# A change to a kernel

A Trainium2 kernel in Tile for eight cores. Each change is traced through the code before it is run; then its result is given, and at the end why.

## The inputs

From the reference program:

~~~python
kernel_name = 'mk_early_fusion_d1_tok_img1024_r4_3e199c'
~~~

The reference program's inputs, by name, type and shape, before any split over the cores:

~~~text
x: bfloat16 [32, 3, 96, 96]
txt: bfloat16 [32, 128, 256]
L0_tok_W_lin: bfloat16 [256, 768]
L0_tok_b_lin: bfloat16 [256]
L0_tok_class_token: bfloat16 [1, 1, 256]
L0_tok_position_embeddings: bfloat16 [1, 37, 256]
L0_attn_Wq: bfloat16 [256, 256]
L0_attn_bq: bfloat16 [256]
L0_attn_Wk: bfloat16 [256, 256]
L0_attn_bk: bfloat16 [256]
L0_attn_Wv: bfloat16 [256, 256]
L0_attn_bv: bfloat16 [256]
L0_attn_Wp: bfloat16 [256, 256]
L0_attn_bp: bfloat16 [256]
L0_ffn_norm_weight: bfloat16 [256]
L0_ffn_router_w: bfloat16 [8, 256]
L0_ffn_router_b: bfloat16 [8]
L0_ffn_fc1_w: bfloat16 [8, 1024, 256]
L0_ffn_fc1_b: bfloat16 [8, 1024]
L0_ffn_fc2_w: bfloat16 [8, 256, 1024]
L0_ffn_fc2_b: bfloat16 [8, 256]
~~~

## The kernel

This version passes the check below. Parts that the changes do not touch are left out, as marked.

~~~python
import ml_dtypes
import numpy as np
from concourse import bass, mybir
from concourse.kernels.custom_comms.operand import get_peer_info
from concourse.libnrt import ArmIdentity
from concourse.kernels.custom_comms.mesh import (
    tile_mesh_allgather_device,
    tile_mesh_alltoall_device,
)
DBG = False
dt = mybir.dt
BF, F32, F16 = dt.bfloat16, dt.float32, dt.float16
ACT = mybir.ActivationFunctionType
ALU = mybir.AluOpType
AX = mybir.AxisListType
RG = [list(range(8))]
NEG = -1e30
CAP = 660
SLOT = 64
NI = [128, 128, 101, 128, 128, 101]
STEPS = [8.0, 0.5, 2.0**-5, 2.0**-9, 2.0**-13, 2.0**-17]
def input_shard_spec():
    s = ("core_a", "core_b", "hbm")
    return {
        "x": (s, None, None, None),
        "txt": (s, None, None),
        "L0_ffn_fc1_w": (s, None, None),
        "L0_ffn_fc1_b": (s, None),
        "L0_ffn_fc2_w": (s, None, None),
    }
def get_mask(src, dst):
    return get_peer_info(src, dst).peer_dma_mask
def _key_pos():
    k = np.arange(126)
    return 4 * (k // 3) + k % 3
class _Pack:
    def __init__(self):
        self.cols, self.parts, self.n = {}, [], 0
    def add(self, name, a):
        full = np.zeros((128, a.shape[1]), np.float32)
        full[: a.shape[0]] = a
        self.cols[name] = (self.n, a.shape[0], a.shape[1])
        self.parts.append(full)
        self.n += a.shape[1]
    def array(self, np_dt):
        return np.concatenate(self.parts, 1).astype(np_dt)
def _constants():
# ... lines 48 to 56 left out
    mb[:, 100:124] = np.tile(dblk, (4, 1))
# ... lines 58 to 87 left out
    cb.add("id4", np.tile(np.eye(32), (4, 4)))
# ... lines 89 to 99 left out
    ch.add("iota", np.tile(np.arange(SLOT) + 1.0, (128, 1)))
# ... lines 101 to 126 left out
def kernel(tc, ins, outs):
    nc = tc.nc
    out = outs[0]
    V, A, G, T, SP = nc.vector, nc.scalar, nc.gpsimd, nc.tensor, nc.sync
# ... lines 131 to 136 left out
    def ti(b):
        return 3 * (b // 2) + b % 2
    def im(i):
        return 3 * i + 2
    def dbg(name, ap):
        if DBG:
            d = nc.dram_tensor("dbg_" + name, list(ap.shape), ap.dtype)
            SP.dma_start(out=d[:], in_=ap)
    import contextlib
    st = contextlib.ExitStack()
    with st:
        P = st.enter_context(tc.sbuf_pool(name="main", bufs=1))
        W = st.enter_context(tc.sbuf_pool(name="work", bufs=3))
        early = contextlib.ExitStack()
        EP = early.enter_context(tc.sbuf_pool(name="early", bufs=1))
        def tile(shape, d, name):
            return P.tile(shape, d, name=name)
        def etile(shape, d, name):
            return EP.tile(shape, d, name=name)
        def wtile(shape, d, tag, bufs=None):
            ctr[0] += 1
            kw = {} if bufs is None else {"bufs": bufs}
            return W.tile(shape, d, name=f"{tag}_{ctr[0]}", tag=tag, **kw)
        xh = etile([96, 2, 3, 192], BF, "xh")
        def load_x(eng, b):
            src = ins["x"][b].rearrange("c (h two) w -> h c (two w)", two=2)
            eng.dma_start(out=xh[(b % 2) * 48 : (b % 2) * 48 + 48, b // 2], in_=src)
        wl = etile([128, 2, 768], BF, "wl")
        cat = tile([128, ca.n], BF, "cat")
        cbt = tile([128, cb.n], BF, "cbt")
        cft = tile([128, cf.n], F32, "cft")
        cht = tile([128, ch.n], F16, "cht")
        txt = tile([128, 4, 256], BF, "txt")
        wq, wk, wv, wp = [tile([128, 2, 256], BF, n) for n in ("wq", "wk", "wv", "wp")]
        def load_w(eng, t, n):
            eng.dma_start(out=t[:], in_=ins["L0_attn_" + n][:].rearrange("(k p) d -> p k d", p=128))
        A.dma_start(out=wl[:], in_=ins["L0_tok_W_lin"][:].rearrange("(k p) f -> p k f", p=128))
        load_x(SP, 0)
        load_x(SP, 1)
        A.dma_start(out=cat[:], in_=d_ca[:])
        load_x(SP, 2)
        load_x(A, 3)
        SP.dma_start(out=txt[:], in_=ins["txt"][:].rearrange("b t d -> t b d"))
        A.preload_act_table_set("natural_log_exp_and_others")
        load_w(SP, wk, "Wk")
        load_w(SP, wq, "Wq")
        def CB(name):
            p_, t_ = (ca, cat) if name in ca.cols else (cb, cbt)
            o, p, n = p_.cols[name]
            return t_[0:p, o : o + n]
        def CH(name):
            o, p, n = ch.cols[name]
            return cht[0:p, o : o + n]
        def CF(name):
            o, p, n = cf.cols[name]
            return cft[0:p, o : o + n]
        ident = CB("ident")
        ones = CB("ones")
        mnegs = tile([128, 4, 4, 32], BF, "mnegs")
        mneg = [mnegs[:, i] for i in range(4)]
        mnegi = tile([128, 4, 4, 32], BF, "mnegi")
        pos = tile([128, 256], BF, "pos")
        wrm = etile([128, 512], BF, "wrm")
        V.memset(wrm[:], 0.0)
        V.memset(pos[:], 0.0)
        clsb = tile([2, 256], BF, "clsb")
        vec = tile([8, 128], BF, "vec")
        for b2 in range(2):
            G.dma_start(out=pos[64 * b2 : 64 * b2 + 37, :], in_=ins["L0_tok_position_embeddings"][0])
        for i, n in enumerate(("L0_attn_bq", "L0_attn_bk", "L0_attn_bv", "L0_ffn_norm_weight")):
            G.dma_start(out=vec[2 * i : 2 * i + 2, :], in_=ins[n][:].rearrange("(k p) -> k p", k=2))
        G.dma_start(out=clsb[0:1, :], in_=ins["L0_tok_class_token"][0])
        G.dma_start(out=clsb[1:2, :], in_=ins["L0_tok_b_lin"][:].unsqueeze(0))
        SP.dma_start(out=cft[:], in_=d_cf[:])
        load_w(SP, wv, "Wv")
        load_w(SP, wp, "Wp")
        SP.dma_start(out=cbt[:], in_=d_cb[:])
        bp = tile([1, 256], BF, "bp")
        SP.dma_start(out=bp[:], in_=ins["L0_attn_bp"][:].unsqueeze(0))
        w1n = etile([128, 8, 256], BF, "w1n")
        SP.dma_start(out=w1n[:], in_=ins["L0_ffn_fc1_w"][0].rearrange("(k p) h -> p k h", p=128))
        w2n = etile([128, 2, 1024], BF, "w2n")
        SP.dma_start(out=w2n[:], in_=ins["L0_ffn_fc2_w"][0].rearrange("(k p) f -> p k f", p=128))
        rw = tile([8, 256], BF, "rw")
        SP.dma_start(out=rw[:], in_=ins["L0_ffn_router_w"][:])
        nwb = etile([128, 256], BF, "nwb")
        SP.dma_start(out=nwb[:], in_=ins["L0_ffn_norm_weight"][:].unsqueeze(0).to_broadcast([128, 256]))
        rb = tile([1, 8], BF, "rb")
        SP.dma_start(out=rb[:], in_=ins["L0_ffn_router_b"][:].unsqueeze(0))
        SP.dma_start(out=cht[:], in_=d_ch[:])
        b2t = tile([8, 256], BF, "b2")
        SP.dma_start(out=b2t[:], in_=ins["L0_ffn_fc2_b"][:])
        xnT = tile([128, 2, 4, 168], BF, "xnT")
        xkT = tile([128, 2, 4, 126], BF, "xkT")
        XT = [etile([96, 8, 128], BF, f"XT{i}") for i in range(2)]
        for i in range(2):
            V.memset(XT[i][:], 0.0)
        V.memset(xnT[:, :, :, 165:168], 0.0)
        WT = etile([96, 8, 256], BF, "WT")
        himg = tile([128, 2, 256], F32, "himg")
        xn = tile([128, 6, 256], BF, "xn")
        mv = tile([128, 6, 2], F32, "mv")
        V.memset(mv[:], 1.0)
        rstd = tile([128, 6], F32, "rstd")
        vecT = tile([128, 8], F32, "vecT")
        bqs = tile([128, 2], F32, "bqs")
        bvT = tile([128, 2], BF, "bvT")
        bkm = tile([128, 2], F32, "bkm")
        bke = tile([128, 2], F32, "bke")
        nmr = tile([128, 6], F32, "nmr")
        wrT = tile([128, 2, 8], BF, "wrT")
        bpr = tile([128, 256], F32, "bpr")
        res = tile([128, 6, 256], F32, "res")
        qT = tile([128, 2, 4, 168], BF, "qT")
        kEO = tile([128, 2, 2, 4, 126], BF, "kEO")
        kE, kO = kEO[:, 0], kEO[:, 1]
        kI = tile([128, 2, 4, 2, 32], BF, "kI")
        vA = tile([128, 4, 16, 17], BF, "vA")
        vI = tile([128, 2, 8, 2, 17], BF, "vI")
        G.memset(vA[:, :, :, 16:17], 1.0)
        G.memset(mnegs[:], 0.0)
        G.memset(mnegi[:], 0.0)
        PTi = tile([128, 4, 4, 64], BF, "PTi")
        G.memset(PTi[:, :, :, 37:64], 1.0)
        yn = tile([128, 6, 256], BF, "yn")
        G.memset(yn[:, 2:6:3, :], 0.0)
        yT = tile([128, 2, 6, 128], BF, "yT")
        h2 = tile([128, 6, 256], F32, "h2")
        xn2 = tile([128, 6, 256], BF, "xn2")
        G.memset(xn2[96:128, 2:6:3, :], 0.0)
        xn2T = tile([128, 2, 6, 128], BF, "xn2T")
        G.memset(xn2T[:, :, 2:6:3, :], 0.0)
        w1o = tile([128, 2, 1024], BF, "w1o")
        w2o = tile([128, 8, 256], BF, "w2o")
        W1 = tile([128, 8, 2048], BF, "W1")
        W2 = tile([128, 8, 2048], BF, "W2")
        mv2 = tile([128, 6, 2], F32, "mv2")
        V.memset(mv2[:], 1.0)
        r2 = tile([128, 6], F32, "r2")
        nm2 = tile([128, 6], F32, "nm2")
        def onehot(zs):
            Gt = wtile([128, 3, 2, SLOT], BF, "G", bufs=3)
            V.tensor_tensor(
                Gt[:],
                CH("iota").unsqueeze(1).unsqueeze(1).to_broadcast([128, 3, 2, SLOT]),
                zs.unsqueeze(3).to_broadcast([128, 3, 2, SLOT]),
                op=ALU.is_equal,
            )
            return Gt
        with tc.psum_pool(name="ps", bufs=3) as PS:
            nxt = [0]
            def ps(d=F32, tag=None):
                ctr[0] += 1
                if tag is None:
                    nxt[0] = (nxt[0] + 1) % 8
                    tag = "ABABABAB"[nxt[0]] + "00112233"[nxt[0]]
                return PS.tile([128, 512 if d == F32 else 1024], d, name=f"ps{ctr[0]}", tag=tag, bufs=1)
            t = ps()
            for i in range(9):
                T.matmul(t[:], wrm[:, 0:128], wrm[:], start=True, stop=True)
            def src_of(i):
                return (txt[:, 2 * (i // 3) + i % 3, :], 128) if i % 3 < 2 else (himg[0:101, i // 3, :], 101)
            def ln_stats(i, src, n, mvt):
                s6 = wtile([128, 6], F32, "s6", bufs=6)
                V.bn_stats(s6[0:n, :], src)
                return lambda: V.bn_aggr(mvt[0:n, i, :], s6[0:n, :])
            def part(a, sl):
                return a.rearrange("p (h i) -> p h i", i=3)[:, :, sl]
            def ln_eps(sl):
                V.tensor_scalar(part(rstd[:], sl), part(mv[:, :, 1], sl), 1e-5, None, op0=ALU.add)
            def ln_exp(sl):
                A.activation(part(rstd[:], sl), part(rstd[:], sl), ACT.Ln)
                A.activation(part(rstd[:], sl), part(rstd[:], sl), ACT.Exp, scale=-0.5)
            def ln_shift(sl):
                V.scalar_tensor_tensor(
                    part(nmr[:], sl), part(mv[:, :, 0], sl), -1.0, part(rstd[:], sl), op0=ALU.mult, op1=ALU.mult
                )
            def stats(i):
                a, n = src_of(i)
                return ln_stats(i, a, n, mv)
            def apply_v(i):
                a, n = src_of(i)
                V.tensor_scalar(
                    xn[0:n, i, :], a, mv[0:n, i, 0:1], rstd[0:n, i : i + 1], op0=ALU.subtract, op1=ALU.mult
                )
            def apply_a(i):
                a, n = src_of(i)
                A.activation(
                    xn[0:n, i, :], a, ACT.Identity, bias=nmr[0:n, i : i + 1], scale=rstd[0:n, i : i + 1]
                )
            wlr = etile([128, 2, 8, 3, 32], BF, "wlr")
            xr = etile([96, 2, 6, 3, 2, 16], BF, "xr")
            def wl_transpose(g):
                t = ps(BF)
                tv = t[0:96, :].rearrange("p (y d) -> p y d", y=4)
                for y in range(4):
                    for k in range(2):
                        T.transpose(
                            tv[:, y, 128 * k : 128 * k + 128],
                            wlr[:, k, 4 * g + y].rearrange("p c m -> p (c m)"),
                            ident,
                        )
                return tv
            def x_transpose(i):
                t = ps(BF)
                tv = t[0:96, 0:576].rearrange("p (w m) -> p w m", w=6)
                for w in range(6):
                    T.transpose(tv[:, w, :], xr[:, i, w].rearrange("p c y m -> p (c y m)"), ident[0:96, 0:96])
                return tv
            def x_evac(copy, i, b2, tv):
                copy(
                    XT[i][:, :, 64 * b2 + 1 : 64 * b2 + 37].rearrange("p y (h w) -> p w h y", w=6),
                    tv[:, :, 48 * b2 : 48 * b2 + 48].rearrange("p w (h y) -> p w h y", y=8),
                )
            def embed(i, lo, t):
                for y in range(lo, lo + 4):
                    T.matmul(t[0:101, 0:256], XT[i][:, y, 0:101], WT[:, y, :], start=(y == 0), stop=False)
                if lo:
                    T.matmul(t[0:101, 0:256], ident[0:101, 0:101], pos[0:101, :], start=False, stop=False)
            def embed_cls(i, t):
                T.matmul(t[0:101, 0:256], CB("sel"), clsb[:], start=False, stop=True)
            def embed_out(i, t):
                A.copy(himg[0:101, i, :], t[0:101, 0:256])
            def xn_transpose(i):
                t = ps(BF)
                n = NI[i]
                for c in range(2):
                    T.transpose(t[:, c * 128 : c * 128 + n], xn[0:n, i, c * 128 : c * 128 + 128], ident[0:n, 0:n])
                return t[:, 0:256].rearrange("p (c m) -> p c m", c=2)
            def text_evac(copy, i, t):
                copy(xnT[:, :, 2 * (i // 3) + i % 3, 37:165], t)
            def image_evac(copy, i, t):
                b0 = 2 * (i // 3)
                copy(xnT[:, :, b0 : b0 + 2, 0:37], t.rearrange("p c (b m) -> p c b m", b=2)[:, :, :, 0:37])
            def dummies(n):
                t = ps()
                for _ in range(n):
                    T.matmul(t[:], wrm[:, 0:128], wrm[:], start=True, stop=True)
# ... lines 375 to 412 left out
                def evac():
                    if on_act:
                        A.activation(dst, tv, ACT.Identity, bias=bqs[:, cc : cc + 1], scale=0.25)
                    else:
                        V.tensor_scalar(dst, tv, 0.25, bqs[:, cc : cc + 1], op0=ALU.mult, op1=ALU.add)
                return evac
            TX, IM = slice(0, 2), slice(2, 3)
            bk = vecT[:, 2:4]
            nw = vecT[:, 6:8]
            with tc.manual_schedule(engines={mybir.EngineType.PE, mybir.EngineType.DVE, mybir.EngineType.Activation}):
# ... lines 423 to 468 left out
                f()
                V.tensor_tensor(bkm[:], bk, CF("me")[:, 1:2].to_broadcast([128, 2]), op=ALU.mult)
                V.tensor_tensor(bke[:], bk, CF("me")[:, 0:1].to_broadcast([128, 2]), op=ALU.mult)
                ln_eps(IM)
                tt = {i: xn_transpose(i) for i in (0, 4, 1, 3)}
# ... lines 474 to 496 left out
                    xnT[:, :, :, 0:36].rearrange("p c b (a r) -> p (c b) a r", r=4)[:, :, :, 0:3],
                )
                V.tensor_copy(xkT[:, :, :, 27:28], xnT[:, :, :, 36:37])
                k0 = project_k(0)
                project_q(0, 0, 37, False)()
                project_q(1, 0, 37, False)()
                k0(1)
                k0(0)
                project_k(1)(0)
                project_k(1)(1)
                V.tensor_copy(bvT[:], vecT[:, 4:6])
            def values(bs):
                for b in bs:
                    t = ps(tag=f"B{b}")
                    for k in range(2):
                        T.matmul(t[0:126, 0:256], xkT[:, k, b, :], wv[:, k, :], start=(k == 0), stop=(k == 1))
                    A.copy(vA[0:126, b, :, 0:16], t[0:126, 0:256].rearrange("p (h d) -> p h d", h=16))
            def image_values():
                t = ps(tag="B0")
                for i in range(2):
                    for b2 in range(2):
                        for par in range(2):
                            q0 = 64 * b2 + 32 * par
                            for k in range(2):
                                T.matmul(
                                    t[q0 : q0 + 32, 256 * i : 256 * i + 256],
                                    xkT[:, k, 2 * i + b2, 0:32],
                                    wv[:, k, :],
                                    start=(k == 0),
                                    stop=(k == 1),
                                    skip_group_check=True,
                                )
                tv = t[:].rearrange("p (i h e d) -> p (i h) e d", i=2, h=8, e=2)
                for par in range(2):
                    A.activation(
                        vI[:, :, :, par, 0:16].rearrange("p i h d -> p (i h) d"),
                        tv[:, :, par, :],
                        ACT.Copy,
                        scale=CF("mp")[:, par : par + 1],
                    )
            def folded_bias():
                t = ps(tag="B1")
                T.matmul(t[:, 0:256], ones[0:1, :], bp[:], start=True, stop=False)
                for k in range(2):
                    T.matmul(
                        t[:, 0:256], bvT[:, k : k + 1].to_broadcast([128, 128]), wp[:, k, :], start=False, stop=(k == 1)
                    )
                A.copy(bpr[:], t[:, 0:256])
                for i in range(6):
                    s, n = src_of(i)
                    G.tensor_tensor(res[0:n, i, :], s, bpr[0:n, :], op=ALU.add)
            def scale_weights():
                for g in range(2):
                    k = slice(4 * g, 4 * g + 4)
                    G.tensor_tensor(w1f[:], w1n[:, k], nwb[:].unsqueeze(1).to_broadcast([128, 4, 256]), op=ALU.mult)
                    G.tensor_tensor(w1n[:, k], w1f[:], w1f[:, :, 255:256].to_broadcast([128, 4, 256]), op=ALU.subtract)
            w1f = etile([128, 4, 256], F32, "w1f")
            def prepare_w1(c, tag):
                t = ps(BF, tag=tag)
                for f in range(8):
                    T.transpose(t[:, 128 * f : 128 * f + 128], w1n[:, f, c * 128 : c * 128 + 128], ident)
                V.tensor_copy(w1o[:, c, :], t[:])
                if c == 1:
                    SP.dma_start(out=w1o[127:128, 1, :], in_=ins["L0_ffn_fc1_b"][:])
                    tile_mesh_allgather_device(
                        tc, W1[:], w1o[:].rearrange("p a b -> p (a b)"), "R p f -> S p R f", replica_groups=RG
                    )
            def prepare_router():
                t = ps(BF, tag="A1")
                for k in range(2):
                    T.transpose(t[:, 8 * k : 8 * k + 8], rw[:, 128 * k : 128 * k + 128], ident[0:8, 0:8])
                for k in range(2):
                    V.tensor_scalar(wrT[:, k, :], t[:, 8 * k : 8 * k + 8], nw[:, k : k + 1], None, op0=ALU.mult)
            def prepare_w2(g, tag, copy):
                t = ps(BF, tag=tag)
                for f in range(4):
                    for c in range(2):
                        T.transpose(
                            t[:, (2 * f + c) * 128 : (2 * f + c) * 128 + 128],
                            w2n[:, c, (4 * g + f) * 128 : (4 * g + f) * 128 + 128],
                            ident,
                        )
                copy(w2o[:, 4 * g : 4 * g + 4, :], t[:].rearrange("p (f h) -> p f h", f=4))
            def khalf(par):
                return kE if par == 0 else kO
            IMG = 4
            mTs = {}
            tiles_of = {0: [0], 1: [1], 2: [3], 3: [4], IMG: [2, 5]}
            def s_group(u, S, grp):
                for j in grp:
                    S[j] = ps(tag=f"A{j}")
                    if u == IMG:
                        r = slice(32 * j, 32 * j + 28)
                        T.matmul(
                            S[j][0:101, 0:224].rearrange("p (s k) -> p s k", s=8),
                            CB("maskqi")[r, :],
                            ident[r, r].unsqueeze(1).to_broadcast([28, 8, 28]),
                            start=True,
                            stop=False,
                            skip_group_check=True,
                        )
                if u != IMG:
                    for c in range(2):
                        for j in grp:
                            r = slice(32 * j, 32 * j + 32)
                            T.matmul(
                                S[j][:, 252 * c : 252 * c + 252].rearrange("p (e k) -> p e k", e=2),
                                qT[r, c, u, 37:165],
                                kEO[r, :, c, u, :],
                                start=(c == 0),
                                stop=False,
                                skip_group_check=True,
                            )
                    for j in grp:
                        r4 = slice(32 * j, 32 * j + 4)
                        T.matmul(
                            S[j][:, 0:504].rearrange("p (s k) -> p s k", s=4)[:, :, 52:126],
                            CB("stairl")[r4, :],
                            CB("ind")[r4, 52:126].unsqueeze(1).to_broadcast([4, 4, 74]),
                            start=False,
                            stop=False,
                            skip_group_check=True,
                        )
                    for t_ in range(4):
                        for j in grp:
                            r = slice(32 * j, 32 * j + 32)
                            k0 = 28 + 24 * t_
                            T.matmul(
                                S[j][:, 0:504].rearrange("p (s k) -> p s k", s=4)[:, :, k0 : k0 + 24],
                                CB("band")[r, 96 - 32 * t_ : 224 - 32 * t_],
                                CB("mband")[r, 100:124].unsqueeze(1).to_broadcast([32, 4, 24]),
                                start=False,
                                stop=(t_ == 3),
                                skip_group_check=True,
                            )
                else:
                    for b in range(4):
                        i, b2 = b // 2, b % 2
                        for c in range(2):
                            for j in grp:
                                r = slice(32 * j, 32 * j + 32)
                                o = 56 * (2 * i + c)
                                T.matmul(
# ... lines 640 to 646 left out
            def s_max(u, grp):
                S = Ss[u]
# ... lines 649 to 666 left out
            def scores(u, grp):
                s_group(u, Ss.setdefault(u, [None] * 4), grp)
# ... lines 669 to 684 left out
            def normalise(y, o, dst, n):
                yv = y[o, 0:272].rearrange("p (h d) -> p h d", h=16)
                rc = wtile([128, 16], F32, "rc")
                V.reciprocal(rc[o, :], yv[:, :, 16])
                V.tensor_tensor(
                    dst.rearrange("p (h d) -> p h d", h=16),
                    yv[:, :, 0:16],
                    rc[o, :].unsqueeze(2).to_broadcast([n, 16, 16]),
                    op=ALU.mult,
                )
            STs = {}
            def st_group(u, grp):
                ST = STs.setdefault(u, {})
                mT = mTs[u]
                for j in grp:
                    ST[j] = ps(tag=f"B{j}")
                    if u == IMG:
                        r = slice(32 * j, 32 * j + 32)
                        T.matmul(
                            ST[j][:, 0:148].rearrange("p (x q) -> p x q", x=4),
                            CB("id4")[r, :],
                            CB("maskti")[r, :].unsqueeze(1).to_broadcast([32, 4, 37]),
                            start=True,
                            stop=False,
                            skip_group_check=True,
                        )
                if u != IMG:
                    for s in range(4):
                        for j in grp:
                            r = slice(32 * j, 32 * j + 32)
                            T.matmul(
                                ST[j][0:126, 128 * s : 128 * s + 128],
# ... lines 717 to 722 left out
                    for t_ in range(4):
                        for j in grp:
                            r = slice(32 * j, 32 * j + 32)
                            T.matmul(
                                ST[j][0:126, :].rearrange("p (s q) -> p s q", s=4)[:, :, 32 * t_ : 32 * t_ + 32],
                                CB("mband")[r, 72 - 24 * t_ : 198 - 24 * t_],
                                ident[r, r].unsqueeze(1).to_broadcast([32, 4, 32]),
                                start=False,
                                stop=False,
                                skip_group_check=True,
                            )
                    for s in range(4):
                        for j in grp:
                            r8 = slice(32 * j, 32 * j + 8)
                            T.matmul(
                                ST[j][0:126, 128 * s : 128 * s + 128],
# ... lines 739 to 745 left out
                for b in range(4):
                    i, b2 = b // 2, b % 2
                    for c in range(2):
                        for j in grp:
                            r = slice(32 * j, 32 * j + 32)
                            o = 37 * (2 * i + c)
                            T.matmul(
# ... lines 753 to 759 left out
                for b2 in range(2):
                    for j in grp:
                        r2_ = slice(32 * j, 32 * j + 2)
                        T.matmul(
                            ST[j][64 * b2 : 64 * b2 + 64, 0:148].rearrange("p (x q) -> p x q", x=4),
# ... lines 765 to 770 left out
            def st_exp(u, grp=(0, 1, 2, 3)):
                PT, ST = PTs[u], STs[u]
                for j in grp:
                    if u != IMG:
                        A.activation(PT[0:126, j], ST[j][0:126, :].rearrange("p (s q) -> p s q", s=4), ACT.Exp)
                    else:
                        A.activation(
                            PT[:, j, :, 0:37], ST[j][:, 0:148].rearrange("p (s q) -> p s q", s=4), ACT.Exp
                        )
            def weights_of(u, grp):
                if u not in PTs:
                    PTs[u] = PTi if u == IMG else wtile([128, 4, 4, 128], BF, "PT", bufs=3)
                st_group(u, grp)
            def mix(u, tags, halves=(0, 1)):
                PT = PTs[u]
                if u != IMG:
                    y = ps(tag=tags[0])
                    yv = y[:, 0:272].rearrange("p (h d) -> p h d", h=16)
                    for j in range(4):
                        for s in range(4):
                            hd = (s // 2) * 8 + 2 * j + s % 2
                            T.matmul(yv[:, hd, :], PT[0:126, j, s, :], vA[0:126, u, hd, :], start=True, stop=True)
                    normalise(y, slice(0, 128), yn[:, ti(u), :], 128)
                    return
                for i in halves:
                    y = ps(tag=tags[i])
                    for b2 in range(2):
                        r = slice(64 * b2, 64 * b2 + 64)
                        for j in range(4):
                            for c in range(2):
                                h0 = 17 * (8 * c + 2 * j)
                                T.matmul(
                                    y[r, h0 : h0 + 34],
                                    PT[r, j, 2 * i + c, :],
                                    vI[r, i, 4 * c + j].rearrange("p e d -> p (e d)"),
                                    start=True,
                                    stop=True,
                                )
                    normalise(y, slice(0, 101), yn[0:101, im(i), :], 101)
            def rows_T(u, copy, tag="A1"):
                tl = tiles_of[u]
                t = ps(BF, tag=tag)
                for x_, i in enumerate(tl):
                    n = NI[i]
                    for c in range(2):
                        o = 256 * x_ + 128 * c
                        T.transpose(t[:, o : o + n], yn[0:n, i, c * 128 : c * 128 + 128], ident[0:n, 0:n])
                for x_, i in enumerate(tl):
                    n = NI[i]
                    copy(
                        yT[:, :, i, 0:n],
                        t[:, 256 * x_ : 256 * x_ + 256].rearrange("p (c m) -> p c m", c=2)[:, :, 0:n],
                    )
            def rstd_of(u):
                tl = tiles_of[u]
                if u == IMG:
                    return r2[0:101, 2:6:3], mv2[0:101, 2:6:3, 1]
                return r2[:, tl[0] : tl[0] + 1], mv2[:, tl[0], 1:2]
            def project_rows(u, tag="A2"):
                tl = tiles_of[u]
                t = ps(tag=tag)
                for x_, i in enumerate(tl):
                    n = NI[i]
                    for c in range(2):
                        T.matmul(
                            t[0:n, 256 * x_ : 256 * x_ + 256], yT[:, c, i, 0:n], wp[:, c, :], start=(c == 0), stop=(c == 1)
                        )
                for x_, i in enumerate(tl):
                    n = NI[i]
                    V.tensor_tensor(h2[0:n, i, :], t[0:n, 256 * x_ : 256 * x_ + 256], res[0:n, i, :], op=ALU.add)
            def stats_rows(u):
                tl = tiles_of[u]
                for i in tl:
                    n = NI[i]
                    ln_stats(i, h2[0:n, i, :], n, mv2)()
                rv, vv = rstd_of(u)
                V.tensor_scalar(rv, vv, 1.0 + 1e-5, 1e-10, op0=ALU.mult, op1=ALU.add)
            def late_stats(tl):
                fs = [ln_stats(i, h2[0 : NI[i], i, :], NI[i], mv2) for i in tl]
                for f in fs:
                    f()
            def late_eps():
                V.tensor_scalar(r2[:, 2:6], mv2[:, 2:6, 1], 1.0 + 1e-5, 1e-10, op0=ALU.mult, op1=ALU.add)
            def late_rstd(sl):
                A.activation(r2[:, sl], r2[:, sl], ACT.Ln)
                A.activation(r2[:, sl], r2[:, sl], ACT.Exp, scale=-0.5)
            def rstd_rows(u):
                rv, vv = rstd_of(u)
                A.activation(rv, rv, ACT.Ln)
                A.activation(rv, rv, ACT.Exp, scale=-0.5)
            def normalise_rows(tl, on_act=False):
                for i in tl:
                    n = NI[i]
                    mean, r = mv2[0:n, i, 0:1], r2[0:n, i : i + 1]
                    if on_act:
                        V.scalar_tensor_tensor(nm2[0:n, i : i + 1], mean, -1.0, r, op0=ALU.mult, op1=ALU.mult)
                        A.activation(
                            xn2[0:n, i, :], h2[0:n, i, :], ACT.Identity, bias=nm2[0:n, i : i + 1], scale=r
                        )
                    else:
                        V.tensor_scalar(xn2[0:n, i, :], h2[0:n, i, :], mean, r, op0=ALU.subtract, op1=ALU.mult)
            def rows2_T(u, copy=A.copy, tag="A3"):
                tl = tiles_of[u]
                t = ps(BF, tag=tag)
                for x_, i in enumerate(tl):
                    n = NI[i]
                    for c in range(2):
                        o = 256 * x_ + 128 * c
                        T.transpose(t[:, o : o + n], xn2[0:n, i, c * 128 : c * 128 + 128], ident[0:n, 0:n])
                for x_, i in enumerate(tl):
                    n = NI[i]
                    copy(
                        xn2T[:, :, i, 0:n],
                        t[:, 256 * x_ : 256 * x_ + 256].rearrange("p (c m) -> p c m", c=2)[:, :, 0:n],
                    )
            order = [0, 1, IMG, 2, 3]
            ALL = (0, 1, 2, 3)
            G.tensor_copy(
                mnegs[:, 0:4, :, 4:8], CB("stair").unsqueeze(1).unsqueeze(1).to_broadcast([128, 4, 4, 4])
            )
            for e in range(2):
                G.tensor_copy(
                    kI[:, :, :, e, :].rearrange("p c b k -> p (c b) k"),
                    kEO[:, e, :, :, 0:32].rearrange("p c b k -> p (c b) k"),
                )
            G.tensor_copy(
                vI[:, :, :, :, 16].rearrange("p i h e -> p (i h) e"),
                CF("mp").unsqueeze(1).to_broadcast([128, 16, 2]),
            )
            ET = mybir.EngineType
            with tc.manual_schedule(engines={ET.PE, ET.DVE, ET.Activation}):
                o = order
                scores(o[0], ALL)
                s_max(o[0], ALL)
                values((0, 1, 2, 3))
                image_values()
                folded_bias()
                scale_weights()
                max_rows(o[0], tag="B2")
                scores(o[1], ALL)
                s_max(o[1], ALL)
                weights_of(o[0], ALL)
                prepare_w2(1, "A2", V.tensor_copy)
                prepare_router()
                st_exp(o[0])
                max_rows(o[1], tag="B0")
                prepare_w2(0, "A0", A.copy)
                tile_mesh_allgather_device(
                    tc, W2[:], w2o[:].rearrange("p a b -> p (a b)"), "R p f -> S p R f", replica_groups=RG
                )
                weights_of(o[1], ALL)
                st_exp(o[1])
                scores(o[2], ALL)
                s_max(o[2], ALL)
                mix(o[0], ("B1",))
                mix(o[1], ("B2",))
                scores(o[3], ALL)
                s_max(o[3], ALL)
                max_rows(o[2], tag="B0")
                rows_T(o[0], A.copy, tag="B3")
                weights_of(o[2], ALL)
                st_exp(o[2])
                project_rows(o[0], tag="B0")
                stats_rows(o[0])
                scores(o[4], ALL)
                s_max(o[4], ALL)
                rows_T(o[1], A.copy, tag="B2")
                max_rows(o[3], tag="B0")
                weights_of(o[3], ALL)
                st_exp(o[3], (0,))
                max_rows(o[4], tag="A3")
                prepare_w1(0, "A0")
                project_rows(o[1], tag="A2")
                prepare_w1(1, "A1")
                st_exp(o[3], (1, 2, 3))
                weights_of(o[4], ALL)
                stats_rows(o[1])
                st_exp(o[4], (0, 1))
                rstd_rows(o[0])
                rstd_rows(o[1])
                st_exp(o[4], (2, 3))
                mix(o[2], ("A3", "A1"))
                mix(o[3], ("A2",))
                rows_T(o[2], A.copy, tag="A0")
                mix(o[4], ("B0",))
                rows_T(o[3], A.copy, tag="A3")
                project_rows(o[2], tag="A1")
                rows_T(o[4], A.copy, tag="B1")
                project_rows(o[3], tag="A2")
                normalise_rows((0, 1), on_act=True)
                late_stats((2, 5))
                project_rows(o[4], tag="B2")
                late_stats((3, 4))
                late_eps()
                late_rstd(slice(2, 6))
                rows2_T(o[0], tag="A0")
                rows2_T(o[1], tag="A3")
                normalise_rows((3,), on_act=True)
                normalise_rows((2, 5, 4))
                L = ps(tag="B0")
                Lv = L[:, 0:48].rearrange("p (i e) -> p i e", i=6)
                def logits(u):
                    for i in tiles_of[u]:
                        T.matmul(Lv[:, i, :], ones[0:1, :], rb[:], start=True, stop=False)
                        for c in range(2):
                            T.matmul(Lv[:, i, :], xn2T[:, c, i, :], wrT[:, c, :], start=False, stop=(c == 1))
                for u in o[:2]:
                    logits(u)
                rows2_T(o[2], tag="A1", copy=V.tensor_copy)
                rows2_T(o[3], tag="B3")
                rows2_T(o[4], tag="A2")
                for u in o[2:]:
                    logits(u)
            early.close()
            late = st.enter_context(tc.sbuf_pool(name="late", bufs=1, reuse_waits="tile"))
            with tc.manual_schedule(engines={ET.PE, ET.DVE, ET.Activation}):
                mx = tile([128, 6], F32, "mx")
                V.tensor_reduce(mx[:], Lv, axis=AX.X, op=ALU.max)
                sh = tile([128, 6, 8], F32, "sh")
                V.tensor_tensor(sh[:], Lv, mx[:].unsqueeze(2).to_broadcast([128, 6, 8]), op=ALU.subtract)
                ex = tile([128, 6, 8], F32, "ex")
                A.activation(ex[:], sh[:], ACT.Exp)
                sm = tile([128, 6], F32, "sm")
                V.tensor_reduce(sm[:], ex[:], axis=AX.X, op=ALU.add)
                ls = tile([128, 6], F32, "ls")
                A.activation(ls[:], sm[:], ACT.Ln)
                lp0 = tile([128, 6, 8], F32, "lp0")
                V.tensor_tensor(lp0[:], sh[:], ls[:].unsqueeze(2).to_broadcast([128, 6, 8]), op=ALU.subtract)
                lp = tile([128, 6, 8], F32, "lp")
                V.scalar_tensor_tensor(
                    lp[:], lp0[:], -104.0, CF("junk").unsqueeze(2).to_broadcast([128, 6, 8]), op0=ALU.max, op1=ALU.add
                )
                lpr = late.tile([128, 6, 8, 16], F32, name="lpr")
                for g, copy in ((0, V.tensor_copy), (1, A.copy)):
                    copy(
                        lpr[:, 3 * g : 3 * g + 3].rearrange("p i e r -> p (i e) r"),
                        lp[:, 3 * g : 3 * g + 3].rearrange("p i e -> p (i e)").unsqueeze(2).to_broadcast([128, 24, 16]),
                    )
                snd = late.tile([128, CAP], F32, name="snd")
                ts = [ps() for _ in range(3)]
                for x_, i in enumerate((0, 1, 3, 4, 2, 5)):
                    T.transpose(
                        ts[x_ // 2][:, 128 * (x_ % 2) : 128 * (x_ % 2) + 128],
                        lpr[:, i].rearrange("p e r -> p (e r)"),
                        CF("identf"),
                    )
                V.tensor_copy(snd[:, 0:256], ts[0][:, 0:256])
                A.copy(snd[:, 256:512], ts[1][:, 0:256])
                V.tensor_copy(
                    snd[:, 512:660].rearrange("p (a m) -> p a m", a=4),
                    ts[2][:, 0:256].rearrange("p (a m) -> p a m", a=4)[:, :, 0:37],
                )
                pr = tile([128, 6, 8], F32, "pr")
                A.activation(pr[:], lp[:], ACT.Exp)
                A.preload_act_table_set("gelu_and_others")
            dbg("lp", lp[:])
            G.memset(xn2[:, :, 255:256], 1.0)
            rcv = late.tile([128, CAP], F32, name="rcv")
            tile_mesh_alltoall_device(
                tc, rcv[:], snd[:], "R (S r) f -> S (R r) f", sizes={"r": 16}, replica_groups=RG
            )
            every = [late.tile([128, 8, 768], BF, name=f"every{h}") for h in range(2)]
            G.memset(every[1][:], 0.0)
            ms = tc.manual_schedule(engines={mybir.EngineType.PE})
            ms.__enter__()
            thr = CF("thr0")
            scr = tile([128, CAP], BF, "scr")
            d16, dq = CH("d16"), CH("dq")
            def count(thr, sel, ncol):
                cnt = wtile([128, 1], F16, "cnt")
                with nc.allow_low_precision(reason="counts up to 660 are exact in fp16"):
                    V.tensor_scalar(scr[:], rcv[:], thr, 0.0, op0=ALU.is_ge, op1=ALU.add, accum_out=cnt[:])
                t = ps()
                T.matmul(t[:, 0:ncol], cnt[:].to_broadcast([128, 128]), sel, start=True, stop=True)
                return t
            def keep_warm(n):
                t = ps()
                for _ in range(n):
                    T.matmul(t[:], ident, cbt[:, 0:512], start=True, stop=True)
            for it in range(6):
                last = it == 5
                t = count(thr, d16, 16)
                nu = 2 if last else 1
                u = wtile([128, 2], F32, "u")
                cc0 = cf.cols["duf" if last else f"du{it}"][0]
                V.tensor_tensor(
                    u[:, 0:nu], thr.to_broadcast([128, nu]), cft[:, cc0 : cc0 + nu], op=ALU.add
                )
                s16 = wtile([128, 16], F32, "s16")
                kk = wtile([128, 1], F32, "kk")
                V.tensor_scalar(
                    s16[:], t[:, 0:16], CAP - 0.5, 0.0, op0=ALU.is_ge, op1=ALU.add, accum_out=kk[:]
                )
                nthr = wtile([128, 2], F32, "nthr")
                V.scalar_tensor_tensor(
                    nthr[:, 0:nu], kk[:].to_broadcast([128, nu]), STEPS[it], u[:, 0:nu], op0=ALU.mult, op1=ALU.add
                )
                thr = nthr[:, 0:1]
            keep_warm(2)
            X = count(thr, dq, 8)
            keep_warm(4)
            th = tile([128, 8, 2], F32, "th")
            V.tensor_copy(th[:, :, 0], nthr[:, 1:2].to_broadcast([128, 8]))
            V.tensor_scalar(th[:, :, 1], X[:, 0:8], -1.0, float(CAP), op0=ALU.mult, op1=ALU.add)
            dbg("th", th[:])
            thx = tile([128, 8, 2], F32, "thx")
            tile_mesh_alltoall_device(tc, thx[:], th[:], "R p S f -> S p R f", replica_groups=RG)
            def bc(ap):
                return ap.unsqueeze(1).to_broadcast([128, 6, 8])
            thi = tile([128, 8], F32, "thi")
            V.tensor_scalar(thi[:], thx[:, :, 0], STEPS[5], None, op0=ALU.add)
# ... lines 1082 to 1085 left out
            gem = tile([128, 6, 8], BF, "gem")
            V.tensor_tensor(gtm, lp[:], bc(thi[:]), op=ALU.is_ge)
            V.tensor_tensor(gem[:], lp[:], bc(thx[:, :, 0]), op=ALU.is_ge)
            V.tensor_tensor(eqm, gem[:], gtm, op=ALU.subtract)
            cs = ps()
            csv = cs[:, 0:96].rearrange("p (i e) -> p i e", i=6)
            T.matmul(csv, CB("tri"), mm[:], start=True, stop=False)
            for i in range(5):
                hi = 3 if i < 2 else 6
                if i != 2:
                    T.matmul(
                        csv[:, i + 1 : hi, 0:8],
                        ones,
                        mm[:, i : i + 1, 0:8].to_broadcast([128, hi - i - 1, 8]),
                        start=False,
                        stop=False,
                    )
                T.matmul(
                    csv[:, i + 1 : 6, 8:16],
                    ones,
                    mm[:, i : i + 1, 8:16].to_broadcast([128, 5 - i, 8]),
                    start=False,
                    stop=(i == 4),
# ... lines 1109 to 1132 left out
            V.tensor_tensor(zf[:], csv[:, :, 0:8], c1[:], op=ALU.add)
            V.tensor_tensor(zf[:, 3:6], zf[:, 3:6], c0[:].unsqueeze(1).to_broadcast([128, 3, 8]), op=ALU.subtract)
            z = tile([128, 6, 8], F16, "z")
            V.tensor_tensor(z[:], zf[:], msk[:], op=ALU.mult)
# ... lines 1137 to 1143 left out
            gn = tile([128, 6, 8], BF, "gn")
            V.tensor_tensor(gn[:], gm[:], den[:].unsqueeze(2).to_broadcast([128, 6, 8]), op=ALU.mult)
            Gs.append(onehot(z[:, 0:3, 2:4]))
            dbg("z", z[:])
# ... lines 1148 to 1152 left out
        with tc.psum_pool(name="pa", bufs=1) as PA, tc.psum_pool(name="pb", bufs=1) as PB:
            def accs(h, tag):
                a2 = PA.tile([128, 2, 256], F32, name=f"acc{tag}{h}", tag="acct")
                a1 = PA.tile([128, 256], F32, name=f"aci{tag}{h}", tag="acci")
                return [a2[:, 0, :], a2[:, 1, :], a1[:]]
            class Job:
                pass
            def gather(tag, h, zs, gp, rows=None, Gt=None, late_gates=False):
# ... lines 1161 to 1163 left out
                def G2(i):
                    return Gt[:, i].rearrange("p e s -> p (e s)")
                xp = PB.tile([128, 258], F32, name=f"xp{tag}", tag="xp", bufs=2)
# ... lines 1167 to 1183 left out
                if not late_gates:
                    for m in range(2):
                        r = slice(64 * m, 64 * m + 64)
                        V.tensor_copy(q.gs[r, :], xp[r, 256 + m : 257 + m])
                q.hm = [None, None]
# ... lines 1189 to 1191 left out
            def gates_of(qs):
                t = PB.tile([128, 512], F32, name="gates", tag="yp")
# ... lines 1194 to 1203 left out
                for k, q in enumerate(qs):
                    for m in range(2):
                        r = slice(64 * m, 64 * m + 64)
                        V.tensor_copy(q.gs[r, :], t[r, 2 * k + m : 2 * k + m + 1])
            def scatter_of(q):
                cp = PB.tile([128, 3, 128], BF, name=f"cp{q.tag}", tag="cp", bufs=1)
                for i in range(3):
                    T.transpose(cp[:, i, :], q.G2(i), ident)
                q.C = wtile([128, 3, 128], BF, "C")
                V.tensor_copy(q.C[:], cp[:])
            def fc1(q, m, w1):
                hp = PB.tile([128, 8, SLOT], F32, name=f"hp{q.tag}_{m}", tag="hp", bufs=2)
# ... lines 1216 to 1226 left out
            def fc2(q, w2):
                yp = PB.tile([128, 512], F32, name=f"yp{q.tag}", tag="yp")[:, 0:256]
# ... lines 1229 to 1239 left out
            def combine(q, acc, first, last):
                for i in range(3):
                    T.matmul(
                        acc[i], q.C[:, i, :], q.ye[:], start=(first and i != 1), stop=last, skip_group_check=True
                    )
            def start_gather(x_, Gt=None):
                h, p = x_ // 4, x_ % 4
                return gather(
                    f"{x_}",
                    h,
                    z[:, 3 * h : 3 * h + 3, 2 * p : 2 * p + 2],
                    lambda i: gn[:, 3 * h + i, 2 * p : 2 * p + 2],
                    Gt=Gt,
                    late_gates=Gt is not None,
                )
            jobs = {}
            with tc.manual_schedule(engines={mybir.EngineType.PE}):
# ... lines 1257 to 1259 left out
                gT = PA.tile([128, 1024], BF, name="gT", tag="acct")
# ... lines 1261 to 1266 left out
            with tc.If(many > SLOT):
# ... lines 1268 to 1274 left out
                xc = late.tile([128, 3, 256], BF, name="xc")
# ... lines 1276 to 1302 left out
            def w1_of(x_):
                return lambda m, o, n: W1[:, 2 * (x_ % 4) + m, o : o + n]
            def w2_of(x_):
                return lambda m, o, n: W2[:, 2 * (x_ % 4) + m, o : o + n]
            def half_acc(h):
                acc = accs(h, "")
                for i in range(3):
                    c0 = 128 * (3 * h + i)
                    T.matmul(
                        acc[i], gnT[:, c0 : c0 + 128], b2t[:], start=(i != 1), stop=False, skip_group_check=True
                    )
                return acc
            def emit(h, acc):
                for i in range(3):
                    n = NI[i]
                    V.tensor_tensor(ot[h][0:n, i, :], acc[i][0:n], h2[0:n, 3 * h + i, :], op=ALU.add)
            def send(h):
                tile_mesh_allgather_device(
                    tc, every[h][:], ot[h][:].rearrange("p i d -> p (i d)"), "R p f -> S p R f", replica_groups=RG
                )
                ev = every[h][:].rearrange("p r (i d) -> p r i d", i=3)
                ov = out.rearrange("(r b) t d -> b t r d", b=4)
                for b in range(2):
                    eng = SP
                    eng.dma_start(out=ov[2 * h + b, 37:165], in_=ev[:, :, b, :])
                    eng.dma_start(out=ov[2 * h + b, 0:37], in_=ev[64 * b : 64 * b + 37, :, 2, :])
            def send_to_first(h):
                ov = out.rearrange("(r b) t d -> b t r d", b=4)
                for b in range(2):
                    SP.dma_start(out=ov[2 * h + b, 37:165, 0], in_=ot[h][:, b, :])
                for b in range(2):
                    SP.dma_start(out=ov[2 * h + b, 0:37, 0], in_=ot[h][64 * b : 64 * b + 37, 2, :])
                cores = [ArmIdentity(k, n=512) for k in range(512)]
                where = {(a.node_id_4, a.logical): a.pa for a in cores}
# ... lines 1337 to 1359 left out
                for b in range(2):
                    SP.dma_start(out=ov[2 * h + b, 37:165, 1:8], in_=ev[:, 1:8, b, :])
                for b in range(2):
                    SP.dma_start(out=ov[2 * h + b, 0:37, 1:8], in_=ev[64 * b : 64 * b + 37, 1:8, 2, :])
            with tc.manual_schedule(engines={mybir.EngineType.PE}):
                fc1(jobs[0], 0, w1_of(0))
# ... lines 1366 to 1388 left out
~~~

## The check

Each version is built for the chip and then run in the instruction-level simulator with its race detector on. The run must end, and the outputs must be finite and agree with the reference within bounds. A version can fail by a data race, a semaphore race, a deadlock, NaN or inf, wrong values, a read of memory that it has not written, or a refusal by the build. The simulator fills memory that was never written with NaN and refuses most reads of bytes that still belong to an earlier tile. Tile gives a tile its slot at its first write; tiles of one tag take their slots in the order in which the code first writes them, while other ready work may be reordered; a deadlock over slots is found when the kernel is built.

## Change 1, to the kernel above

~~~diff
--- before.py
+++ after.py
@@ -223,6 +223,8 @@
         SP.dma_start(out=nwb[:], in_=ins["L0_ffn_norm_weight"][:].unsqueeze(0).to_broadcast([128, 256]))
         rb = tile([1, 8], BF, "rb")
         SP.dma_start(out=rb[:], in_=ins["L0_ffn_router_b"][:].unsqueeze(0))
+        w1o = tile([128, 2, 1024], BF, "w1o")
+        SP.dma_start(out=w1o[127:128, 1, :], in_=ins["L0_ffn_fc1_b"][:])
         SP.dma_start(out=cht[:], in_=d_ch[:])
         b2t = tile([8, 256], BF, "b2")
         SP.dma_start(out=b2t[:], in_=ins["L0_ffn_fc2_b"][:])
@@ -266,7 +268,6 @@
         G.memset(xn2[96:128, 2:6:3, :], 0.0)
         xn2T = tile([128, 2, 6, 128], BF, "xn2T")
         G.memset(xn2T[:, :, 2:6:3, :], 0.0)
-        w1o = tile([128, 2, 1024], BF, "w1o")
         w2o = tile([128, 8, 256], BF, "w2o")
         W1 = tile([128, 8, 2048], BF, "W1")
         W2 = tile([128, 8, 2048], BF, "W2")
@@ -555,9 +556,9 @@
                 t = ps(BF, tag=tag)
                 for f in range(8):
                     T.transpose(t[:, 128 * f : 128 * f + 128], w1n[:, f, c * 128 : c * 128 + 128], ident)
-                V.tensor_copy(w1o[:, c, :], t[:])
+                n = 128 - c
+                V.tensor_copy(w1o[0:n, c, :], t[0:n])
                 if c == 1:
-                    SP.dma_start(out=w1o[127:128, 1, :], in_=ins["L0_ffn_fc1_b"][:])
                     tile_mesh_allgather_device(
                         tc, W1[:], w1o[:].rearrange("p a b -> p (a b)"), "R p f -> S p R f", replica_groups=RG
                     )
@@ -945,10 +946,9 @@
                 st_exp(o[3], (1, 2, 3))
                 weights_of(o[4], ALL)
                 stats_rows(o[1])
-                st_exp(o[4], (0, 1))
+                st_exp(o[4])
                 rstd_rows(o[0])
                 rstd_rows(o[1])
-                st_exp(o[4], (2, 3))
                 mix(o[2], ("A3", "A1"))
                 mix(o[3], ("A2",))
                 rows_T(o[2], A.copy, tag="A0")
@@ -962,11 +962,11 @@
                 project_rows(o[4], tag="B2")
                 late_stats((3, 4))
                 late_eps()
-                late_rstd(slice(2, 6))
                 rows2_T(o[0], tag="A0")
                 rows2_T(o[1], tag="A3")
+                late_rstd(slice(2, 6))
                 normalise_rows((3,), on_act=True)
-                normalise_rows((2, 5, 4))
+                normalise_rows((4, 2, 5))
                 L = ps(tag="B0")
                 Lv = L[:, 0:48].rearrange("p (i e) -> p i e", i=6)
                 def logits(u):
@@ -976,10 +976,10 @@
                             T.matmul(Lv[:, i, :], xn2T[:, c, i, :], wrT[:, c, :], start=False, stop=(c == 1))
                 for u in o[:2]:
                     logits(u)
+                rows2_T(o[4], tag="A2")
+                rows2_T(o[3], tag="B3")
                 rows2_T(o[2], tag="A1", copy=V.tensor_copy)
-                rows2_T(o[3], tag="B3")
-                rows2_T(o[4], tag="A2")
-                for u in o[2:]:
+                for u in (o[4], o[3], o[2]):
                     logits(u)
             early.close()
             late = st.enter_context(tc.sbuf_pool(name="late", bufs=1, reuse_waits="tile"))
@@ -1000,18 +1000,12 @@
                 V.scalar_tensor_tensor(
                     lp[:], lp0[:], -104.0, CF("junk").unsqueeze(2).to_broadcast([128, 6, 8]), op0=ALU.max, op1=ALU.add
                 )
-                lpr = late.tile([128, 6, 8, 16], F32, name="lpr")
-                for g, copy in ((0, V.tensor_copy), (1, A.copy)):
-                    copy(
-                        lpr[:, 3 * g : 3 * g + 3].rearrange("p i e r -> p (i e) r"),
-                        lp[:, 3 * g : 3 * g + 3].rearrange("p i e -> p (i e)").unsqueeze(2).to_broadcast([128, 24, 16]),
-                    )
                 snd = late.tile([128, CAP], F32, name="snd")
                 ts = [ps() for _ in range(3)]
                 for x_, i in enumerate((0, 1, 3, 4, 2, 5)):
                     T.transpose(
                         ts[x_ // 2][:, 128 * (x_ % 2) : 128 * (x_ % 2) + 128],
-                        lpr[:, i].rearrange("p e r -> p (e r)"),
+                        lp[:, i].unsqueeze(2).to_broadcast([128, 8, 16]),
                         CF("identf"),
                     )
                 V.tensor_copy(snd[:, 0:256], ts[0][:, 0:256])
~~~

### Trace

1. Hunks in order.
   - (a) `w1o` (4096 bytes per partition, pool "main") is created earlier, and the fc1 bias DMA into `w1o[127:128, 1, :]` is issued there on SP.
   - (b) The old `w1o` tile line goes.
   - (c) `prepare_w1` copies `t[0:n]` to `w1o[0:n, c, :]` with `n = 128 - c`, and its bias DMA goes.
   - (d) `st_exp(o[4])` becomes one call before the two `rstd_rows`.
   - (e) `late_rstd` moves behind two `rows2_T`; the normalise order becomes 4, 2, 5.
   - (f) The `rows2_T` and logits order becomes o[4], o[3], o[2], with tags A2, B3, A1.
   - (g) `lpr` and its two copies go; six transposes read `lp[:, i].unsqueeze(2).to_broadcast([128, 8, 16])`.

2. Hunks a to c: is any byte of `w1o` unwritten, or written by the wrong party? For c=0, n=128, so columns 0..1023 of all 128 partitions come from DVE. For c=1, n=127, so columns 1024..2047 of partitions 0..126 come from DVE. Partition 127 of that half comes from the DMA. The two writers are disjoint and together cover the tile. Previously the DMA overwrote what the copy had put in row 127; now the copy leaves that row out, so the bias survives even though the DMA comes first. The final bytes are the same.

3. Does the allgather still follow the bias DMA? `tile_mesh_allgather_device(tc, W1[:], w1o[:]...` reads the whole tile under the same tile object. Both DVE copies and the DMA are recorded writers, so the read depends on all three. The Trainium skill's page on DMA says that only the full completion semaphore shows the data has landed; Tile generates that wait from the recorded dependency. The DVE operands start at partition 0 on both sides, and `t[0:127]` is a bf16 PSUM read into SBUF, which is legal. The name is bound before `prepare_w1` is called, and the pool is "main" in both versions, so its size is unchanged.

4. Hunk d. `o[4]` is 3, not IMG. `st_exp(3)` with the default group runs four exponentials, reading ST in B0..B3 and writing `PT[0:126, j]`. The split before covered the same j in the same order, with `rstd_rows` between the halves. Can this order make a cycle? The exponentials need `weights_of(o[4])` on PE, issued earlier; `rstd_rows` needs `stats_rows` on DVE, also earlier. `mix(o[2])` and later users of B0 (`mix(o[4])`), B1, B2 and B3 come later in PE order. Nothing that the exponentials need waits for `rstd_rows`, so no cycle forms.

5. Hunk e, order on ACT: `normalise_rows((0, 1), on_act=True)`, copies of `rows2_T(o[0])` and `rows2_T(o[1])`, then `late_rstd`, then tile 3. The copies need PE transposes of `xn2` tiles 0 and 1, which ACT wrote earlier. In PE order these stand behind `project_rows(o[4], tag="B2")`, which needs `yT` from an earlier ACT copy. `late_rstd` needs `late_eps` on DVE, which needs the `h2` rows; those come before. DVE then waits at `nm2` of tile 3 for `late_rstd`, and nothing ahead of `late_rstd` needs a later DVE instruction. Each chain points backwards.

6. Are values read before `late_rstd` writes them? `r2[:, 2:6]` is used only by tiles 3, 4, 2, 5, all normalised after the moved call. Tiles 0 and 1 use `r2` columns from `rstd_rows`. The new placement reads nothing early.

7. Hunk f, slots. A2 was last held by `project_rows(o[3])`, read by a DVE add; A1 by `project_rows(o[2])`, likewise; B3 by the ST of o[4], read by `st_exp`. All those readers precede on their engines. New order on PE: transposes of tile 4 (A2), tile 3 (B3), tiles 2 and 5 (A1). ACT copies tile 4 and then tile 3; DVE copies 2 and 5 after normalising 4, 2, 5. ACT's tile-4 copy waits for DVE's normalise of 4, which waits only for `late_rstd`. No engine waits on a later instruction of its own.

8. Does the changed logits order disturb accumulation in the shared bank B0? Each `Lv[:, i, :]` group is one start matmul and two accumulating ones, closed before the next i. The Trainium skill's PSUM page says a start clears written-bits of the whole bank, not the data. A closed group's sums therefore stay. The sequence 0, 1, 4, 3, 2, 5 covers all six columns before `V.tensor_reduce(mx[:], Lv`.

9. Hunk g, values. `lpr[p, i, e, r]` was `lp[p, i, e]` repeated 16 times over r, flattened as 16e+r. The broadcast pattern walks e with step 1 and r with step 0, giving the same 128 elements in the same order. The transposed partition 16e+r holds the same row. dtype stays F32 with `CF("identf")`, output F32 in `ts`. Writers: `lp` is fully written by the DVE `scalar_tensor_tensor` just above, and no printed line rewrites it.

10. Is the three-dimensional operand legal for `T.transpose`? Other printed transposes flatten to two dimensions, such as `wlr[...].rearrange("p c m -> p (c m)")`, so a shape check is conceivable. On the hardware side, the Trainium skill's SBUF page takes partitions from dim 0 alone and lets later dims be element steps, up to a 4-D pattern; here dim 0 steps one row, then [1, 8] and [0, 16]. The kernel already gives PE a step-0 operand in both roles: `cnt[:].to_broadcast([128, 128])` as stationary, and `ident[r, r].unsqueeze(1).to_broadcast([28, 8, 28])` as a 3-D moving operand. Its free count is 128, matching the output. No printed line shows the builder's own dimension check, which leaves a residue of doubt.

11. Removing `lpr` shifts "late" tiles down by 3072 bytes: `snd` now lies at 0..2639 and `rcv` at 2640..5279, on memory of "early". Do early readers still hold those bytes? `reuse_waits="tile"` makes the reuse wait per tile; the kernel gains space. `rcv` and `every` are still separate tiles, with unchanged writers.

12. The left-out bodies (`max_rows`, `gather`, `fc1` and others) are untouched. Weighing: every ordering change closes, and the bias row is covered by disjoint writers. The riskiest new access is the broadcast `lp` operand of the transpose. It closes by `to_broadcast([128, 8, 16])` giving 128 free elements in the old order, with only a builder shape refusal left open. The forecast is a pass.

Verdict before the run: it passes the check (chance of passing: 80 in 100).

### Result

The version was refused by the build.

~~~text
AssertionError: matmul: the stationary operand (lhsT) lowers to [[48, 128], [1, 8], [0, 16]], which must be a [K, M] pattern with exactly one free dimension (got 3 dims including the partition dim); slice or rearrange lhsT so its free dims merge (the compiler back end: "RHS AP can only have one free dimension")
~~~

## Trying a fix

The message prints the stationary operand of a transpose. Step 48 over 128 partitions is the row of `lp`, 6 × 8 elements; [1, 8] is e and [0, 16] is the repeat r of `lp[:, i].unsqueeze(2).to_broadcast([128, 8, 16])`. Two free dims that each count more than one element merge only if the outer step equals the inner step times its count: 0 × 16 is 0, not 1. Hunk g set this off. Step 10 left the builder's check open, and its precedents do not cover this: `cnt` has one free dim, and the 3-D `ident` pattern is a moving operand. Output partition 16e+r takes its column from the stationary side, so swapping roles cannot help. A repair that keeps these transposes must supply 128 mergeable elements. Materialising them in `lpr` does so with exact fp32 values; only those lines of hunk g return. No other printed stationary operand has this slip.

~~~diff
--- before.py
+++ after.py
@@ -1001,4 +1001,10 @@
                     lp[:], lp0[:], -104.0, CF("junk").unsqueeze(2).to_broadcast([128, 6, 8]), op0=ALU.max, op1=ALU.add
                 )
+                lpr = late.tile([128, 6, 8, 16], F32, name="lpr")
+                for g, copy in ((0, V.tensor_copy), (1, A.copy)):
+                    copy(
+                        lpr[:, 3 * g : 3 * g + 3].rearrange("p i e r -> p (i e) r"),
+                        lp[:, 3 * g : 3 * g + 3].rearrange("p i e -> p (i e)").unsqueeze(2).to_broadcast([128, 24, 16]),
+                    )
                 snd = late.tile([128, CAP], F32, name="snd")
                 ts = [ps() for _ in range(3)]
@@ -1006,5 +1012,5 @@
                     T.transpose(
                         ts[x_ // 2][:, 128 * (x_ % 2) : 128 * (x_ % 2) + 128],
-                        lp[:, i].unsqueeze(2).to_broadcast([128, 8, 16]),
+                        lpr[:, i].rearrange("p e r -> p (e r)"),
                         CF("identf"),
                     )
~~~

In `lpr`, e steps by 16 and r by 1, so 16 × 1 merges them into one free dim of 128. The tile takes 3072 bytes again, a layout in "late" that the passing kernel had. The early bias DMA, the disjoint writers of `w1o` and the reordered exponentials, normalisations and logits stay. Their waits point backwards on each engine, but the refusal may have hidden a deadlock or race there; that is the remaining risk. Chance of passing: 90 in 100.

The patched version passed the check.

The run confirms that a mergeable `lpr` row satisfies the build, and that hunks a to f pass together with it; none was tested alone, and the patched version was not run on a chip. The patch cures the fault for the check. It gives up the whole of hunk g: the `lpr` tile, 3072 bytes per partition, and its two copies return. The rest of the change stays.

## Why change 1 failed

The deciding rule comes from the builder's own check, as the message gives it: the stationary operand of a matmul may have one free dimension after merging. A transpose passes its data operand in that role, so the rule reaches it too. The count of elements does not decide the matter; the steps do. Before the change, the copies into `lpr` wrote the repeats out in memory, and the flattened row walked 128 adjacent elements, which lower to one dimension.

On a chip. The build refuses this version, so no program exists and nothing reaches a chip.

The trace in hindsight. Step 10 met the right operand but judged it by the wrong evidence and left the builder's check open; step 12 then closed the operand by its 128 free elements, with that check still left open. Neither of its precedents shows a stationary operand with two free dimensions. The general 4-D layout was taken to cover the stationary role, and a free count of 128 was taken as enough.

The printed code hinted otherwise: `wlr[...]`, `xr[...]` and the removed `lpr` line all flatten a multi-dimensional transpose input. Step 10 named the `wlr` line and left "a residue of doubt" without testing whether steps 1 and 0 merge.

Step 11 is loose. `lpr` holds 6 × 8 × 16 × 4 = 3072 bytes as stated, but the offsets 0..2639 and 2640..5279 are assumed, since the code prints no addresses. The refusal came before any run of that layout, and the patched version has `lpr` back, so the layout without it stays untested.

The reorderings that steps 4 to 8 accept were not at fault: the patched version keeps them and passed.

To carry over. When a materialised copy feeding the stationary side of a matmul or transpose is replaced by a broadcast view, check that its free dimensions merge into one: where each counts more than one element, this needs at least that the outer step equals the inner step times the inner count. A multi-dimensional moving operand is no evidence for the stationary one.
